# A change to a kernel

A Trainium2 kernel in raw Bass for eight cores. Each change is traced through the code before it is run; then its result is given, and at the end why.

## The inputs

From the reference program:

~~~python
kernel_name = 'mk_adj_resnorm_d1_adj_256_2a7fae'
_drawn_inputs = setup_inputs
def setup_inputs(seed: int = 0):
    np.random.seed(seed)
    _w = jnp.asarray
    def _rec_inputs():
        import jax
        import jax.numpy as jnp
        _gk = jax.random.key(seed)
        x = -0.0005207 + 1.001 * jax.random.normal(jax.random.fold_in(_gk, 1), (8, 2048, 256), jnp.float32)
        _w = (1.0 + jnp.arange(2048, dtype=jnp.float32)) ** -0.5
        _w = _w / _w.mean()
        _pij = jnp.clip(0.0078125 * _w[:, None] * _w[None, :], 0.0, 1.0)
        _a = jax.random.uniform(jax.random.fold_in(_gk, 2), (8, 2048, 2048)) < _pij
        adj = _a.astype(jnp.int32)
        return x, adj
    x, adj = _rec_inputs()
    def _L0_gnn_setup():
        import jax, jax.numpy as jnp
        import numpy as np
        B, N, D = (8, 1024, 256)
        H, HO = (4, 64)
        T = 5
        NEG = -1000000000.0
        EPS = 1e-06
        key = jax.random.key(seed)
        ks = jax.random.split(key, 6)
        nodes_embed = jax.random.normal(ks[0], (B, N, D), dtype=jnp.float32)
        node_adj = jax.random.randint(ks[1], (B, N, N), 0, T + 1)
        W = jax.random.normal(ks[2], (H, D, HO), dtype=jnp.float32) * (1.0 / np.sqrt(D))
        a_src = jax.random.normal(ks[3], (H, T, HO), dtype=jnp.float32) * 0.1
        a_dst = jax.random.normal(ks[4], (H, T, HO), dtype=jnp.float32) * 0.1
        bias = jnp.zeros((H, HO), dtype=jnp.float32)
        ln_gamma = jnp.ones((H, HO), dtype=jnp.float32)
        ln_beta = jnp.zeros((H, HO), dtype=jnp.float32)
        return {'nodes_embed': nodes_embed, 'node_adj': node_adj, 'W': W, 'a_src': a_src, 'a_dst': a_dst, 'bias': bias, 'ln_gamma': ln_gamma, 'ln_beta': ln_beta}
    _L0_gnn_all = _L0_gnn_setup()
    _L0_gnn_in = {k: v for k, v in _L0_gnn_all.items() if k in ('W', 'a_src', 'a_dst', 'bias', 'ln_gamma', 'ln_beta', )}
    del _L0_gnn_all
    return {
        "x": x,
        "adj": adj,
        "L0_gnn_W": _L0_gnn_in["W"],
        "L0_gnn_a_src": _L0_gnn_in["a_src"],
        "L0_gnn_a_dst": _L0_gnn_in["a_dst"],
        "L0_gnn_bias": _L0_gnn_in["bias"],
        "L0_gnn_ln_gamma": _L0_gnn_in["ln_gamma"],
        "L0_gnn_ln_beta": _L0_gnn_in["ln_beta"],
    }
def setup_inputs(seed=0):
    import zlib
    import numpy as np
    out = dict(_drawn_inputs(seed))
    spreads = {'L0_gnn_bias': (0.0, 0.1), 'L0_gnn_ln_gamma': (1.0, 0.2), 'L0_gnn_ln_beta': (0.0, 0.1)}
    factors = {}
    for name, (base, spread) in spreads.items():
        noise = np.random.default_rng([zlib.crc32(name.encode()), seed]).standard_normal(out[name].shape)
        drawn = base * np.exp(spread * noise) if base else spread * noise
        out[name] = jnp.asarray(drawn.astype(out[name].dtype))
    for name, factor in factors.items():
        out[name] = (out[name] * factor).astype(out[name].dtype)
    return out
~~~

## The kernel

This version passes the check below. Parts that the changes do not touch are left out, as marked.

~~~python
import numpy as np
from contextlib import ExitStack
import concourse.bass as bass
from concourse import mybir
F32 = mybir.dt.float32
F16 = mybir.dt.float16
BF16 = mybir.dt.bfloat16
F8 = mybir.dt.float8e4
U32 = mybir.dt.uint32
I32 = mybir.dt.int32
ALU = mybir.AluOpType
ACT = mybir.ActivationFunctionType
AX = mybir.AxisListType
CORES = 8
P = 128
EDGE4 = 0x38383838
NOT_EDGE4 = 0xC7C7C7C7
BIG = 2.0 ** 100
QUANTUM = 1.5 * 2.0 ** -40
SCALE = 4096.0
TINY = 2.0 ** -90
SLOPE = 0.01
EPS_HEAD = 1e-6
EPS_OUT = 1e-5
NEG = -1e9
SPAN_LIMIT = 11.0
LOW_LIMIT = 60.0
SIZE_LIMIT = 1e6
H_LIMIT = 15.9
HALVES = 2
WARM_BEATS = 80
ORDER = [(half, h) for half in range(2) for h in range(4)]
FEATURE_ORDER = list(range(8, 16)) + list(range(8))
OPERAND_ORDER = (0, 2, 1, 3)
MASK_SLOTS = 6
U_SLOTS = 4
SCORE_ROWS = 3
UNIT_STEPS = 28
OUT_STEPS = 4
FIRST_STORES = 16 * 4
class Steps:
    def __init__(self, sem):
        self.sem, self.base, self.n = sem, 0, 0
    def rebase(self, base):
        self.base, self.n = base, 0
    def chain(self, eng, ins):
        ins.then_inc(self.sem, 1)
        self.n += 1
        eng.wait_ge(self.sem, self.base + self.n)
def wait(eng, sem, value):
    if value > 0:
        eng.wait_ge(sem, value)
def adj_resnorm(nc, x, adj, x_cols, adj_cols, w, w_rows, w_cols, a_cols, a_src, a_dst, bias, gamma, beta, out):
    with nc.sbuf_tensor("flag", [1, 1], I32) as flag, nc.semaphore("y_out") as stored:
        fast_pass(nc, flag, stored, x, x_cols, adj_cols, w_rows, w_cols, a_cols, bias, gamma, beta, out)
        general_pass(nc, flag, stored, x, adj, w, a_src, a_dst, bias, gamma, beta, out)
def fast_pass(nc, flag, y_out, x, x_cols, adj_cols, w_rows, w_cols, a_cols, bias, gamma, beta, out):
    _, N, D = x.shape
    H, HO = gamma.shape
    KB = D // P
    TILES = N // P
    Q = TILES // 4
    HALF = N // HALVES
    HT = HALF // P
    UNITS = HALVES * H
    E1 = HO + 1
    SC = 2 * H
    WE = D + SC
    assert (N, D, H, HO) == (2048, 256, 4, 64) and TILES * SC == P
    TAIL = [(0, 4), (4, 4)]
    ctx = ExitStack()
    with ctx:
        def sb(name, shape, dt=F32):
            return ctx.enter_context(nc.sbuf_tensor(name, shape, dt))
        def sem(name):
            return ctx.enter_context(nc.semaphore(name))
# ... lines 77 to 83 left out
        xT = sb("xT", [P, Q, KB, 512])
        xr = xT[:].rearrange("p q k i -> p (q k i)").rearrange("p (t d) -> p t d", d=D)
# ... lines 86 to 100 left out
        betaB = sb("betaB", [P, D])
# ... lines 102 to 114 left out
        mv = sb("mv", [P, HT, 2])
        mvt = sb("mvt", [P, HT, 2])
        mvh = sb("mvh", [P, HT, 2])
        rs2 = sb("rs2", [P, HT])
        rst = sb("rst", [P, HT])
        rsh = sb("rsh", [P, HT])
        nmr = sb("nmr", [P, 2, HT])
        epsH = sb("epsH", [P, 1])
        epsO = sb("epsO", [P, 1])
# ... lines 124 to 130 left out
        acc = ctx.enter_context(nc.psum_tensor("acc", [P, 8, 512], F32))
        tiles = acc[:].rearrange("p b (t e) -> p (b t) e", t=2)
        SPREAD, MISC = 4, 6
        rows_d = nc.dram_tensor("score_rows", [P, P], F32).ap()
# ... lines 135 to 142 left out
        xr_in = [sem(f"xr_in{i}") for i in range(HALVES)]
# ... lines 144 to 173 left out
        used = sem("used")
# ... lines 175 to 177 left out
        ln1 = sem("ln1")
        res = sem("res")
        var2 = sem("var2")
        std2 = sem("std2")
        varh = sem("varh")
        stdh = sem("stdh")
        vart = sem("vart")
        stdt = sem("stdt")
        nm_done = sem("nm_done")
        y_done = sem("y_done")
        y_last = sem("y_last")
        v_step = sem("v_step")
        p_step = sem("p_step")
# ... lines 191 to 193 left out
        def words(t, i, w):
            return t[:, i:i + w].rearrange("p w i c -> p (w i c)").bitcast(U32)
        def edge_words(m, w=1):
            return words(Mt[:, m // Q], m % Q, w)
        def rows_of(t):
            return t[0].rearrange("(t p) d -> p t d", p=P)
        block = ctx.enter_context(nc.Block())
        @block.sync
        def _(sp):
            sp.dma_start(aa[:], a_cols.rearrange("i e g s -> (i e) g s")).then_inc(a_in, 16)
            for j in range(2):
                sp.dma_start(xT[:, j], x_cols[j]).then_inc(x_in[j], 16)
            sp.dma_start(We[:, :, 0:D], w_rows).then_inc(we_in, 16)
            for j in range(2, Q):
                sp.dma_start(xT[:, j], x_cols[j]).then_inc(x_in[j], 16)
            for dst, src in ((biasB, bias), (gammaB, gamma), (betaB, beta)):
                sp.dma_start(dst[:], src.rearrange("(o h) e -> o (h e)", o=1).to_broadcast([P, D])).then_inc(const_in, 16)
            sp.wait_ge(rows_set, 1)
            sp.dma_start(rows_d, rowsS[:]).then_inc(rows_out, 16)
            sp.wait_ge(rows_out, 16)
            flat = rows_d.rearrange("(h s t) p -> h s (t p)", h=H, s=2)
            def load_scores(n):
                half, h = ORDER[n]
                if n >= SCORE_ROWS:
                    sp.wait_ge(u_done, 4 * (n - SCORE_ROWS) + 4)
                src = flat[h, 0:1, half * HALF:(half + 1) * HALF]
                sp.dma_start(sB[:, n % SCORE_ROWS, :], src.to_broadcast([P, HALF])).then_inc(sB_in[n], 16)
            load_scores(2)
            load_scores(3)
            sp.wait_ge(h_full, TILES)
            sp.wait_ge(sB_full, 4)
            sp.wait_ge(x_summed, Q)
            for half in range(HALVES):
                sp.wait_ge(adj_in[2 * half + 5], 16)
                sp.dma_start(xr[:, half * HT:(half + 1) * HT, :], rows_of(x)[:, half * HT:(half + 1) * HT, :]
                             ).then_inc(xr_in[half], 16)
                load_scores(4 + half)
            for n in range(6, UNITS):
                load_scores(n)
            def store(ready, value, t0, nt):
                sp.wait_ge(ready, value)
                sp.dma_start(rows_of(out)[:, t0:t0 + nt, :], xr[:, t0:t0 + nt, :]).then_inc(y_out, 16)
            store(y_done, 1, 0, HT)
            store(y_done, 2, HT, 4)
            store(y_last, 1, HT + 4, 2)
            store(y_last, 2, HT + 6, 2)
        @block.gpsimd
        def _(pool):
            ps = Steps(p_step)
            G = nc.gpsimd
            def chain(ins):
                ps.chain(pool, ins)
            chain(G.memset(ident[:], 0.0))
            G.affine_select(out=ident[:], in_=ident[:], compare_op=ALU.not_equal, fill=1.0,
                            base=0, pattern=[[-1, P]], channel_multiplier=1).then_inc(made, 1)
            pool.wait_ge(made, 1)
            def load_edges(m):
                pool.dma_start(Mt[:, m // Q, m % Q], adj_cols[m]).then_inc(adj_in[m], 16)
            def operands(h, j, t0, nt):
                ts = slice(t0, t0 + nt)
                t = Tt[:, 0:nt]
                hi, lo = Xh[h][:, ts, 2 * E1 * j:2 * E1 * j + E1], Xh[h][:, ts, 2 * E1 * j + E1:2 * E1 * (j + 1)]
                factors = Bx[:, j, h, ts].unsqueeze(2).to_broadcast([P, nt, E1])
                chain(G.tensor_tensor(t, hx[:, ts, h, :], factors, ALU.mult))
                chain(G.tensor_scalar(hi, t, 1.0, 0.0, ALU.mult, ALU.add))
                return G.tensor_tensor(lo, t, hi, ALU.subtract)
            def residual_in(half):
                pool.wait_ge(xr_in[half], 16)
                for t in range(half * HT, (half + 1) * HT, 2):
                    v = xr[:, t:t + 2, :]
                    chain(G.tensor_tensor(v, v, betaB[:].unsqueeze(1).to_broadcast([P, 2, D]), ALU.add))
            def head_apply(n):
                half, h = ORDER[n]
                shape = [P, HT, HO]
                pool.wait_ge(ln1, n + 1)
                v = hx[:, half * HT:(half + 1) * HT, h, 0:HO]
                y = xr[:, half * HT:(half + 1) * HT, h * HO:(h + 1) * HO]
                chain(G.tensor_tensor(v, v, mv1[:, n, :, 0:1].to_broadcast(shape), ALU.subtract))
                chain(G.tensor_tensor(v, v, rs1[:, n].unsqueeze(2).to_broadcast(shape), ALU.mult))
                chain(G.tensor_tensor(v, v, gammaB[:, h * HO:(h + 1) * HO].unsqueeze(1).to_broadcast(shape), ALU.mult))
                G.tensor_tensor(y, y, v, ALU.add).then_inc(res, 1)
            pool.wait_ge(x_in[2], 16)
            for m in range(4):
                load_edges(m)
            pool.wait_ge(bx_done, 1)
            for i, q in enumerate(OPERAND_ORDER):
                pool.wait_ge(h_out, FEATURE_ORDER.index(4 * q + 3) + 1)
                chain(operands(0, 0, 4 * q, 4))
                operands(0, 1, 4 * q, 4).then_inc(x_prep0, 1)
                pool.wait_ge(x_prep0, i + 1)
            for h in range(1, H):
                for g in range(2):
                    if h < 3:
                        load_edges(2 + 2 * h + g)
                    chain(operands(h, 0, 8 * g, 8))
                    operands(h, 1, 8 * g, 8).then_inc(x_prep, 1)
                    pool.wait_ge(x_prep, 2 * (h - 1) + g + 1)
            pool.wait_ge(const_in, 16 * 3)
            residual_in(0)
            for n in range(4):
                head_apply(n)
            residual_in(1)
            for n in range(4, UNITS - 1):
                head_apply(n)
        @block.scalar
        def _(act):
            act.dma_start(wc[:], w_cols).then_inc(w_in, 16)
            def sum_features(j):
                act.wait_ge(x_in[j], 16)
                junk = Gm[:, j].rearrange("p i c -> p (i c)").bitcast(F32).rearrange("p (k i) -> p k i", k=KB)
                for kb in range(KB):
                    last = nc.scalar.activation(junk[:, kb], xT[:, j, kb, :], ACT.Copy,
                                                accum_out=xpart[:, kb, j:j + 1])
                last.then_inc(x_summed, 1)
            def compare(n, q):
                h, k = ORDER[n][1], 4 * n + q
                if n == 0:
                    act.wait_ge(d_done, q + 1)
                if q == 0:
                    if n < 2:
                        act.wait_ge(sB_set, 2 * n + 2)
                    else:
                        act.wait_ge(sB_in[n], 16)
                wait(act, gl_done, k + 1 - U_SLOTS)
                for c in range(4):
                    last = nc.scalar.activation(Us[:, q, :, c], sB[:, n % SCORE_ROWS, :], ACT.Relu,
                                                bias=dpos[:, h, 4 * q + c:4 * q + c + 1], scale=BIG, saturate=False)
                last.then_inc(u_done, 1)
            def deviation(src, dst, src_sem, dst_sem, value, eps):
                act.wait_ge(src_sem, value)
                nc.scalar.activation(dst, src, ACT.Sqrt, bias=eps[:, 0:1], scale=1.0).then_inc(dst_sem, 1)
            def head_deviation(n):
                deviation(mv1[:, n, :, 1], rs1[:, n], var1, std1, n + 1, epsH)
            def normalise(half, t0, nt, rs, value):
                act.wait_ge(nm_done, value)
                for t in range(t0, t0 + nt):
                    v = xr[:, half * HT + t, :]
                    last = nc.scalar.activation(v, v, ACT.Identity, bias=nmr[:, half, t:t + 1], scale=rs[:, t:t + 1])
                last.then_inc(y_done, 1)
            act.wait_ge(dset, 1)
            nc.scalar.activation(primed[:], epsH[:], ACT.Exp)
            for j in range(Q - 1):
                sum_features(j)
            for n in range(UNITS):
                for q in range(Q):
                    compare(n, q)
                    if (n, q) == (0, 0):
                        sum_features(Q - 1)
                    if (n, q) == (0, 2):
                        act.wait_ge(dd_done, 1)
                        for dst, src, scale in ((Bx[:, 0], dd[:], 1.0), (Bx[:, 1], dd[:], SLOPE), (rowf[:], sm[:], SLOPE - 1.0)):
                            nc.scalar.activation(dst, src, ACT.Exp, scale=scale).then_inc(exp_done, 1)
                    if 2 <= n < 7 and q == 3:
                        head_deviation(n - 2)
                    if (n, q) == (7, 2):
                        head_deviation(5)
                        deviation(mv[:, :, 1], rs2[:], var2, std2, 1, epsO)
            head_deviation(6)
            normalise(0, 0, HT, rs2, 1)
            for g, (t0, nt) in enumerate(TAIL):
                deviation(mvh[:, t0:t0 + nt, 1], rsh[:, t0:t0 + nt], varh, stdh, g + 1, epsH)
                deviation(mvt[:, t0:t0 + nt, 1], rst[:, t0:t0 + nt], vart, stdt, g + 1, epsO)
                if g == 0:
                    normalise(1, t0, nt, rst, 2)
        @block.tensor
        def _(pe):
            pe.wait_ge(ones_set, 1)
            for _ in range(WARM_BEATS):
                nc.tensor.matmul(acc[:, MISC + 1, 0:P], ones[:], ones[:], start=True, stop=True)
            pe.wait_ge(w_in, 16)
# ... lines 364 to 371 left out
            def spread_scores(h, c):
                pe.wait_ge(x_in[c], 16)
                for kb in range(KB):
                    w = We[:, kb, D + 2 * h:D + 2 * h + 1].to_broadcast([P, P])
                    last = nc.tensor.matmul(acc[:, SPREAD + c, :], w, xT[:, c, kb, :], start=(kb == 0), stop=(kb == KB - 1))
                last.then_inc(sB_full, 1)
# ... lines 378 to 384 left out
            def project(i):
                t = FEATURE_ORDER[i]
                cols = WE if t >= HT else D
                wait(pe, h_out, i - 3)
                pe.wait_ge(x_in[t // 4], 16)
                for kb in range(KB):
                    last = nc.tensor.matmul(acc[:, i % 4, 0:cols], xT[:, t // 4, kb, t % 4 * P:(t % 4 + 1) * P],
                                            We[:, kb, 0:cols], start=(kb == 0), stop=(kb == KB - 1))
                last.then_inc(h_full, 1)
# ... lines 394 to 406 left out
            nc.tensor.matmul(acc[:, MISC, 256:256 + 2 * SC], mx[:].to_broadcast([2 * SC, P]), ident[0:2 * SC, 0:2 * SC],
                             start=True, stop=True).then_inc(mx_spread, 1)
            project(10)
            project(11)
# ... lines 411 to 417 left out
                                        start=(kb == 0), stop=(kb == KB - 1))
            last.then_inc(mean_full, 1)
            for i in range(12, TILES):
                project(i)
            pe.wait_ge(h_out, TILES)
            pe.wait_ge(hs_done, 1)
            def sums(n, q):
                h, k = ORDER[n][1], 4 * n + q
                pe.wait_ge(gl_done, k + 1)
                if n == 0:
                    pe.wait_ge(x_prep0, max(OPERAND_ORDER.index(i) for i in range(q + 1)) + 1)
                elif n < H and q % 2 == 0:
                    pe.wait_ge(x_prep, 2 * (h - 1) + q // 2 + 1)
                if (n, q) == (1, 0):
                    pe.wait_ge(sB_set, 4)
                if q == 0:
                    wait(pe, acc_free, n - 1)
                for t in range(HT):
                    to = tiles[:, 8 * (n % 2) + t]
                    for c in range(4):
                        upper, lower = (m[:, k % MASK_SLOTS, t * P:(t + 1) * P, c] for m in (Gm, Lm))
                        v = Xh[h][:, 4 * q + c]
                        first = q == 0 and c == 0 and t % 2 == 0
                        nc.tensor.matmul(to[:, 0:E1], upper, v[:, 0:E1], start=first, stop=False, skip_group_check=True)
                        nc.tensor.matmul(to[:, 0:E1], upper, v[:, E1:2 * E1], start=False, stop=False, skip_group_check=True)
                        nc.tensor.matmul(to[:, E1:2 * E1], lower, v[:, 2 * E1:3 * E1], start=False, stop=False,
                                         skip_group_check=True)
                        last = nc.tensor.matmul(to[:, E1:2 * E1], lower, v[:, 3 * E1:4 * E1], start=False,
                                                stop=(q == Q - 1 and c == 3), skip_group_check=True)
                    if q == Q - 1:
                        last = nc.tensor.matmul(to[:, 0:E1], ones[:], hs[:, h, :], start=False, stop=True, skip_group_check=True)
                    if t % 4 == 3:
                        last.then_inc(used, 1)
            for n in range(UNITS):
                for q in range(Q):
                    sums(n, q)
            pe.wait_ge(flag_in, 1)
            pe.wait_ge(acc_free, UNITS - 1)
            nc.tensor.matmul(acc[0:1, 0, 0:1], guard[:, 0:1], guard[:, 1:2], start=True, stop=True).then_inc(flag_sum, 1)
        @block.vector
        def _(dve):
            vs = Steps(v_step)
            V = nc.vector
            def chain(ins):
                vs.chain(dve, ins)
            def take_scores(q):
                dve.wait_ge(s_full, q + 1)
                src = acc[:, MISC + q % 2, 0:4 * SC].rearrange("p (t h s) -> p h s t", t=4, h=H)
                V.tensor_scalar(sd[:, :, :, 4 * q:4 * q + 4], src, QUANTUM, QUANTUM, ALU.add, ALU.subtract).then_inc(s_out, 1)
                dve.wait_ge(s_out, q + 1)
                positions(q)
            def take_spread(h):
                for c in range(2):
                    dve.wait_ge(sB_full, 2 * h + c + 1)
                    V.tensor_scalar(sB[:, h, 512 * c:512 * (c + 1)], acc[:, SPREAD + c, :], QUANTUM, QUANTUM,
                                    ALU.add, ALU.subtract).then_inc(sB_set, 1)
            def positions(q):
                V.tensor_scalar(dpos[:, :, 4 * q:4 * q + 4], sd[:, :, 1, 4 * q:4 * q + 4], BIG, None, ALU.mult).then_inc(d_done, 1)
            def take_features(i):
# ... lines 477 to 482 left out
                last.then_inc(h_out, 1)
            def masks(n, q, w=2):
                m, k = ORDER[n][0] * Q + q, 4 * n + q
                slot = k % MASK_SLOTS
                for i in range(w):
                    dve.wait_ge(adj_in[m + i], 16)
                wait(dve, used, 2 * (k + w - 1 - MASK_SLOTS) + 2)
                dve.wait_ge(u_done, k + w)
                u = words(Us, q, w)
                V.tensor_tensor(words(Gm, slot, w), u, edge_words(m, w), ALU.bitwise_and)
                V.scalar_tensor_tensor(words(Lm, slot, w), u, 0xFFFFFFFF, edge_words(m, w), ALU.bitwise_xor,
                                       ALU.bitwise_and).then_inc(gl_done, w)
            def look(m):
                dve.wait_ge(adj_in[m], 16)
                chain(V.tensor_tensor(seen[:], edge_words(0) if m == 1 else seen[:], edge_words(m), ALU.bitwise_or))
            def evacuate(n, t0, nt):
                half, h = ORDER[n]
                a = tiles[:, 8 * (n % 2) + t0:8 * (n % 2) + t0 + nt]
                factors = rowf[:, h, half * HT + t0:half * HT + t0 + nt].unsqueeze(2).to_broadcast([P, nt, E1])
                w = low[:, t0:t0 + nt]
                dve.wait_ge(used, 8 * n + 6 + (t0 + nt) // 4)
                chain(V.tensor_tensor(w, a[:, :, E1:2 * E1], factors, ALU.mult))
                chain(V.tensor_tensor(a[:, :, 0:E1], a[:, :, 0:E1], w, ALU.add))
            def finish(n, t0, nt):
                half, h = ORDER[n]
                a = tiles[:, 8 * (n % 2) + t0:8 * (n % 2) + t0 + nt]
                v, r = a[:, :, 0:HO], rd[:, t0:t0 + nt]
                chain(V.reciprocal(r, a[:, :, HO]))
                chain(V.tensor_tensor(v, v, r.unsqueeze(2).to_broadcast([P, nt, HO]), ALU.mult))
                chain(V.tensor_tensor(v, v, biasB[:, h * HO:(h + 1) * HO].unsqueeze(1).to_broadcast([P, nt, HO]), ALU.add))
                dst = hx[:, half * HT + t0:half * HT + t0 + nt, h, 0:HO]
                last = V.scalar_tensor_tensor(dst, v, 0.0, dst, ALU.max, ALU.add)
                if n < UNITS - 1:
                    last.then_inc(acc_free, 1)
                    dve.wait_ge(acc_free, n + 1)
                else:
                    chain(last)
            def unit(n):
                evacuate(n, 0, HT)
                if n == 0:
                    dve.wait_ge(const_in, 16 * 3)
                finish(n, 0, HT)
            def head_stats(n):
                half, h = ORDER[n]
                for t in range(HT):
                    last = V.bn_stats(st[:, t, :], hx[:, half * HT + t, h, 0:HO])
                chain(last)
                for t in range(HT):
                    last = V.bn_aggr(mv1[:, n, t, :], st[:, t, :])
                last.then_inc(var1, 1)
            def head_factors(n):
                dve.wait_ge(std1, n + 1)
                V.reciprocal(rs1[:, n], rs1[:, n]).then_inc(ln1, 1)
            def out_stats(half, t0, nt, i, cols):
                for t in range(t0, t0 + nt):
                    last = V.bn_stats(st2[:, t, 6 * i:6 * i + 6], xr[:, half * HT + t, cols])
                chain(last)
            def out_variance(t0, nt, parts, m, var_sem, value):
                for t in range(t0, t0 + nt):
                    last = V.bn_aggr(m[:, t, :], st2[:, t, 0:6 * parts])
                last.then_inc(var_sem, 1)
                dve.wait_ge(var_sem, value)
            def out_factors(half, t0, nt, m, rs, std_sem, value):
                dve.wait_ge(std_sem, value)
                r = rs[:, t0:t0 + nt]
                chain(V.reciprocal(r, r))
                V.scalar_tensor_tensor(nmr[:, half, t0:t0 + nt], m[:, t0:t0 + nt, 0], -1.0, r, ALU.mult, ALU.mult
                                       ).then_inc(nm_done, 1)
            def largest(i, t0, nt):
                V.tensor_reduce(guard[:, 12 + i:13 + i], hx[:, t0:t0 + nt, :, 0:HO], AX.XYZ, ALU.max, apply_absolute_value=True)
# ... lines 553 to 558 left out
            def mean_first():
                dve.wait_ge(mean_full, 1)
                chain(V.tensor_scalar(hf[:, :, 0:HO], acc[:, MISC + 1, 0:D].rearrange("p (h e) -> p h e", h=H), TINY, None, ALU.mult))
                chain(V.tensor_copy(hpart[:], hf[:]))
            def mean_rest(i):
                chain(V.scalar_tensor_tensor(hf[:], hpart[:], place[:, i:i + 1], hf[:], ALU.mult, ALU.add))
                if i == 0:
                    chain(V.tensor_copy(hpart[:], hf[:]))
                else:
                    V.tensor_scalar(hs[:], hf[:], place[:, 2:3], None, ALU.mult).then_inc(hs_done, 1)
            def score_guard():
                V.tensor_tensor(guard[:, 4:8], mmb[:, 1:SC:2], mmb[:, SC + 1:2 * SC:2], ALU.add)
                chain(V.tensor_tensor(guard[:, 8:12], mmb[:, SC:2 * SC:2], mmb[:, 1:SC:2], ALU.subtract))
                V.tensor_reduce(viol[:, 3:4], guard[:, 12:15], AX.X, ALU.max)
                V.tensor_reduce(viol[:, 0:1], guard[:, 4:8], AX.X, ALU.max)
                V.tensor_reduce(viol[:, 1:2], guard[:, 8:12], AX.X, ALU.max)
                chain(V.tensor_reduce(viol[:, 2:3], mmb[:], AX.X, ALU.max))
                for i, limit in enumerate((SPAN_LIMIT, LOW_LIMIT, SIZE_LIMIT, H_LIMIT)):
                    last = V.tensor_scalar(viol[:, i:i + 1], viol[:, i:i + 1], limit, None, ALU.is_gt)
                chain(last)
            def edge_guard():
                chain(V.tensor_scalar(seen[:], seen[:], NOT_EDGE4, None, ALU.bitwise_and))
                chain(V.tensor_reduce(guard[:, 3:4], seen[:], AX.X, ALU.max))
                chain(V.tensor_scalar(guard[:, 3:4], guard[:, 3:4], 0.0, None, ALU.is_gt))
                chain(V.tensor_reduce(guard[:, 0:1], viol[:], AX.X, ALU.max))
                V.tensor_tensor(guard[:, 0:1], guard[:, 0:1], guard[:, 3:4], ALU.max).then_inc(flag_in, 1)
# ... lines 585 to 607 left out
            dve.wait_ge(x_summed, Q)
            V.tensor_reduce(xtot[:], xpart[:], AX.X, ALU.add).then_inc(xtot_done, 1)
            dve.wait_ge(xtot_done, 1)
            take_features(4)
# ... lines 612 to 618 left out
            V.tensor_reduce(pm[:, 0:SC], view, AX.X, ALU.max)
            V.tensor_reduce(pm[:, SC:2 * SC], view, AX.X, ALU.min, negate=True).then_inc(pm_done, 1)
            take_features(8)
            dve.wait_ge(pm_turned, 1)
# ... lines 623 to 629 left out
            V.tensor_tensor(dd[:], sd[:, :, 1, :], top, ALU.subtract)
            V.tensor_tensor(sm[:], sd[:, :, 0, :], top, ALU.add).then_inc(dd_done, 1)
            take_features(10)
            dve.wait_ge(exp_done, 2)
# ... lines 634 to 646 left out
            dve.wait_ge(h_out, TILES)
            largest(0, 0, 4)
            largest(1, 4, 4)
            largest(2, HT, HT)
            dve.wait_ge(exp_done, 3)
            for n in range(1, UNITS):
                if n >= 3:
                    head_factors(n - 3)
                masks(n, 0)
                if n == 1:
                    look(1)
                if n == 2:
                    score_guard()
                    look(2)
                if n == 3:
                    look(4)
                if n == 4:
                    look(6)
                if n == 7:
                    head_factors(5)
                    unit(6)
                    head_stats(6)
                masks(n, 2)
                if n < 7:
                    unit(n - 1)
                    head_stats(n - 1)
                if n == 2:
                    look(3)
                if n == 3:
                    look(5)
                if n == 4:
                    look(7)
                    edge_guard()
                if n == 6:
                    dve.wait_ge(res, 4)
                    out_stats(0, 0, HT, 0, slice(0, D))
                    out_variance(0, HT, 1, mv, var2, 1)
            head_factors(6)
            n, h = UNITS - 1, H - 1
            out_factors(0, 0, HT, mv, rs2, std2, 1)
            dve.wait_ge(res, 7)
            out_stats(1, 0, HT, 0, slice(0, h * HO))
            g_last = gammaB[:, h * HO:(h + 1) * HO]
            for g, (t0, nt) in enumerate(TAIL):
                ts = range(t0, t0 + nt)
                evacuate(n, t0, nt)
                finish(n, t0, nt)
                for t in ts:
                    last = V.bn_stats(st[:, t, :], hx[:, HT + t, h, 0:HO])
                chain(last)
                for t in ts:
                    last = V.bn_aggr(mvh[:, t, :], st[:, t, :])
                last.then_inc(varh, 1)
                dve.wait_ge(varh, g + 1)
                for t in ts:
                    v = hx[:, HT + t, h, 0:HO]
                    last = V.scalar_tensor_tensor(v, v, mvh[:, t, 0:1], g_last, ALU.subtract, ALU.mult)
                chain(last)
                dve.wait_ge(stdh, g + 1)
                chain(V.reciprocal(rsh[:, t0:t0 + nt], rsh[:, t0:t0 + nt]))
                for t in ts:
                    y = xr[:, HT + t, h * HO:(h + 1) * HO]
                    last = V.scalar_tensor_tensor(y, hx[:, HT + t, h, 0:HO], rsh[:, t:t + 1], y, ALU.mult, ALU.add)
                chain(last)
                out_stats(1, t0, nt, 1, slice(h * HO, D))
                out_variance(t0, nt, 2, mvt, vart, g + 1)
                out_factors(1, t0, nt, mvt, rst, stdt, g + 1)
            dve.wait_ge(nm_done, 1 + len(TAIL))
            for t in ts:
                v = xr[:, HT + t, :]
                last = V.tensor_scalar(v, v, rst[:, t:t + 1], nmr[:, 1, t:t + 1], ALU.mult, ALU.add)
                if t % 2 == 1:
                    last.then_inc(y_last, 1)
            dve.wait_ge(flag_sum, 1)
            V.tensor_copy(flag[:], acc[0:1, 0, 0:1]).then_inc(flag_set, 1)
def general_pass(nc, flag, stored, x, adj, w, a_src, a_dst, bias, gamma, beta, out):
    NB, N, D = x.shape
    H, _, HO = w.shape
    TY = a_src.shape[1]
    KB = D // P
    TILES = N // P
    ES = 2 * TY
    SC = H * ES
    ctx = ExitStack()
    with ctx:
        def sb(name, shape, dt=F32):
            return ctx.enter_context(nc.sbuf_tensor("g_" + name, shape, dt))
        def psum(name, shape):
            return ctx.enter_context(nc.psum_tensor("g_" + name, shape, F32))
        def sem(name):
            return ctx.enter_context(nc.semaphore("g_" + name))
# ... lines 738 to 749 left out
        xT = sb("xT", [P, KB, P])
# ... lines 751 to 757 left out
        betaB = sb("betaB", [P, D])
# ... lines 759 to 766 left out
        mv = sb("mv", [P, 2])
# ... lines 768 to 772 left out
        rows_d = nc.dram_tensor("all_score_rows", [SC, N], F32).ap()
        const_in, x_in, adj_in, ed_in, xr_in = (sem(n) for n in ("const_in", "x_in", "adj_in", "ed_in", "xr_in"))
# ... lines 775 to 792 left out
        y_done = sem("y_done")
# ... lines 794 to 796 left out
        def settled(eng):
            eng.sem_inc(settled_at, 1)
        def tile_of(t, b, r):
            return t[b, r * P:(r + 1) * P]
        def units(b, unit):
            for h in range(H):
                for r in range(TILES):
                    unit(b * (H * TILES) + (r + h * TILES), h, r)
        block = ctx.enter_context(nc.Block())
        @block.sync
        def _(sp):
            with sp.If(sp.value_load(flag[0:1, 0:1]) != 0):
                sp.wait_ge(stored, FIRST_STORES)
                for kb in range(KB):
                    sp.dma_start(Wf[:, kb], w[:, kb * P:(kb + 1) * P, :].rearrange("h p e -> p h e")
                                 ).then_inc(const_in, 16)
                for h in range(H):
                    for s, a in enumerate((a_src, a_dst)):
                        at = h * ES + s * TY
                        sp.dma_start(aa[at:at + TY, :], a[h]).then_inc(const_in, 16)
                for dst, src in ((gammaB, gamma), (betaB, beta), (biasB, bias)):
                    sp.dma_start(dst[:], src.rearrange("(o h) e -> o (h e)", o=1).to_broadcast([P, D])
                                 ).then_inc(const_in, 16)
                sp.sem_inc(rows_free, 1)
                for b in range(NB):
                    for t in range(TILES):
                        v = b * TILES + t
                        sp.wait_ge(x_turned, v + 1)
                        settled(sp)
                        sp.dma_start(xin[:], tile_of(x, b, t)).then_inc(x_in, 16)
                    sp.wait_ge(h_taken, (b + 1) * TILES + 1)
                    sp.dma_start(rows_d, rows[:]).then_inc(rows_out, 16)
                    sp.wait_ge(rows_out, (b + 1) * 16)
                    sp.sem_inc(rows_free, 1)
                    for h in range(H):
                        sp.wait_ge(w_done, b * (H * TILES) + (h * TILES + 1))
                        src = rows_d[h * ES + TY:(h + 1) * ES].rearrange("(o t) n -> o (t n)", o=1)
                        sp.dma_start(dB[:].rearrange("p t n -> p (t n)"), src.to_broadcast([P, TY * N])).then_inc(ed_in, 16)
                        for r in range(TILES):
                            sp.wait_ge(adj_taken, b * (H * TILES) + (r + h * TILES) + 1)
                            settled(sp)
                            sp.dma_start(adjI[:], tile_of(adj, b, r)).then_inc(adj_in, 16)
                    for r in range(TILES):
                        v = b * TILES + r
                        sp.wait_ge(x_turned, (b + 1) * TILES + 1)
                        settled(sp)
                        sp.dma_start(xin[:], tile_of(x, b, r)).then_inc(xr_in, 16)
                        sp.wait_ge(y_done, v + 1)
                        settled(sp)
                        sp.dma_start(tile_of(out, b, r), y[:]).then_inc(y_out, 16)
                        sp.wait_ge(y_out, (v + 1) * 16)
                        settled(sp)
                sp.wait_ge(y_out, NB * TILES * 16)
            sp.wait_ge(stored, FIRST_STORES)
            sp.nop()
        @block.gpsimd
        def _(pool):
            with pool.If(pool.value_load(flag[0:1, 0:1]) != 0):
                pool.wait_ge(stored, FIRST_STORES)
                nc.gpsimd.memset(ident[:], 0.0)
                nc.gpsimd.memset(mhalf[:], -0.5).then_inc(start_step, 1)
                pool.wait_ge(start_step, 1)
                nc.gpsimd.affine_select(out=ident[:], in_=ident[:], compare_op=ALU.not_equal, fill=1.0,
                                        base=0, pattern=[[-1, P]], channel_multiplier=1).then_inc(made, 1)
                pool.wait_ge(made, 1)
                def rstd(index, src_sem, dst_sem):
                    pool.wait_ge(src_sem, index + 1)
                    nc.gpsimd.tensor_tensor(rs[:], vv[:], mhalf[:], ALU.pow).then_inc(dst_sem, 1)
                for b in range(NB):
                    units(b, lambda u, h, r: rstd(u, var_done, rs_done))
                    for r in range(TILES):
                        rstd(b * TILES + r, var2_done, rs2_done)
            pool.nop()
        @block.scalar
        def _(act):
            with act.If(act.value_load(flag[0:1, 0:1]) != 0):
                act.wait_ge(stored, FIRST_STORES)
                def unit(u, h, r):
                    act.wait_ge(w_done, u + 2)
                    nc.scalar.activation(prob[:], wt[:], ACT.Exp, bias=nmax[:, 0:1], scale=1.0,
                                         accum_out=den[:, 0:1]).then_inc(p_done, 1)
                    act.wait_ge(pt_full, u + 1)
                    nc.scalar.copy(probT[:], tr[:].rearrange("p b i -> p (b i)")).then_inc(pt_out, 1)
                for b in range(NB):
                    units(b, unit)
            act.nop()
        @block.tensor
        def _(pe):
            with pe.If(pe.value_load(flag[0:1, 0:1]) != 0):
                pe.wait_ge(stored, FIRST_STORES)
                pe.sem_inc(x_turned, 1)
                pe.wait_ge(made, 1)
                pe.wait_ge(const_in, 16 * (KB + 2 * H + 3))
                for kb in range(KB):
                    for h in range(H):
                        nc.tensor.transpose(tr[0:HO, kb, h * P:(h + 1) * P], Wf[:, kb, h, :], ident[:])
                nc.tensor.transpose(tr[0:HO, KB, 0:SC], aa[:], ident[0:SC, 0:SC]).then_inc(w_turned, 1)
                pe.wait_ge(w_taken, 1)
                for kb in range(KB):
                    for h in range(H):
                        at = kb * SC + h * ES
                        last = nc.tensor.matmul(pr[:, 0, at:at + ES], wT[:, kb, h * P:(h + 1) * P],
                                                aT[:, h * ES:(h + 1) * ES], start=True, stop=True)
                last.then_inc(we_full, 1)
                pe.wait_ge(we_done, 1)
                def project(v):
                    pe.wait_ge(x_in, (v + 1) * 16)
                    for kb in range(KB):
                        last = nc.tensor.transpose(tr[:, 0, kb * P:(kb + 1) * P], xin[:, kb * P:(kb + 1) * P], ident[:])
                    last.then_inc(x_turned, 1)
                    pe.wait_ge(xT_done, v + 1)
                    for kb in range(KB):
                        flags = dict(start=(kb == 0), stop=(kb == KB - 1))
                        nc.tensor.matmul(pr[:, 0, 0:D], xT[:, kb], Wf[:, kb].rearrange("p h e -> p (h e)"), **flags)
                    for kb in range(KB):
                        flags = dict(start=(kb == 0), stop=(kb == KB - 1))
                        nc.tensor.matmul(pr[:, 1, 0:SC], xT[:, kb], Ws[:, kb], **flags)
                    for kb in range(KB):
                        flags = dict(start=(kb == 0), stop=(kb == KB - 1))
                        last = nc.tensor.matmul(ao[0:SC, 0:P], Ws[:, kb], xT[:, kb], **flags)
                    last.then_inc(h_full, 1)
                def unit(u, h, r):
                    pe.wait_ge(p_done, u + 1)
                    for t in range(TILES):
                        last = nc.tensor.transpose(tr[:, t // 4, t % 4 * P:(t % 4 + 1) * P], prob[:, t * P:(t + 1) * P], ident[:])
                    last.then_inc(pt_full, 1)
                    pe.wait_ge(pt_out, u + 1)
                    for t in range(TILES):
                        last = nc.tensor.matmul(ao[:, 0:HO], probT[:, t * P:(t + 1) * P], hx[:, t, h, :],
                                                start=(t == 0), stop=(t == TILES - 1))
                    last.then_inc(o_full, 1)
                for b in range(NB):
                    for t in range(TILES):
                        pe.wait_ge(h_taken, b * TILES + t + 1)
                        project(b * TILES + t)
                    units(b, unit)
            pe.nop()
        @block.vector
        def _(dve):
            V = nc.vector
# ... lines 937 to 952 left out
                def unit(s, u, h, r):
                    dve.wait_ge(adj_in, (u + 1) * 16)
                    V.tensor_copy(adjF[:], adjI[:]).then_inc(adj_taken, 1)
                    s.chain(dve, V.tensor_copy(es[:], sc[:, bass.ds(r, 1), h * ES:h * ES + TY].rearrange("p o t -> p (o t)")))
                    dve.wait_ge(adj_taken, u + 2)
                    for t in range(TY):
                        to = wt if t == 0 else part
                        s.chain(dve, V.tensor_scalar(part[:], dB[:, t, :], es[:, t:t + 1], None, ALU.add))
                        s.chain(dve, V.scalar_tensor_tensor(to[:], adjF[:], t + 1.0, part[:], ALU.is_equal, ALU.mult))
                        if t:
                            s.chain(dve, V.tensor_tensor(wt[:], wt[:], part[:], ALU.add))
                    s.chain(dve, V.scalar_tensor_tensor(wt[:], wt[:], SLOPE, wt[:], ALU.mult, ALU.max))
                    s.chain(dve, V.tensor_scalar(part[:], adjF[:], 0.0, NEG, ALU.is_equal, ALU.mult))
                    s.chain(dve, V.tensor_tensor(wt[:], wt[:], part[:], ALU.add))
                    V.tensor_reduce(nmax[:], wt[:], AX.X, ALU.max, negate=True).then_inc(w_done, 1)
                    dve.wait_ge(o_full, u + 1)
                    s.chain(dve, V.reciprocal(den[:], den[:]))
                    s.chain(dve, V.tensor_scalar(o[:], ao[:, 0:HO], den[:, 0:1], None, ALU.mult))
                    s.chain(dve, V.tensor_tensor(o[:], o[:], biasB[:, h * HO:(h + 1) * HO], ALU.add))
                    s.chain(dve, V.tensor_scalar(o[:], o[:], 0.0, None, ALU.max))
                    own = hx[:, bass.ds(r, 1), h, :].rearrange("p o e -> p (o e)")
                    s.chain(dve, V.tensor_tensor(o[:], o[:], own, ALU.add))
                    norm(s, o, HO, EPS_HEAD, u, var_done, rs_done)
                    s.chain(dve, V.tensor_tensor(o[:], o[:], gammaB[:, h * HO:(h + 1) * HO], ALU.mult))
                    dst = ho[:, bass.ds(r, 1), h * HO:(h + 1) * HO].rearrange("p o e -> p (o e)")
                    s.chain(dve, V.tensor_tensor(dst, o[:], betaB[:, h * HO:(h + 1) * HO], ALU.add))
                    assert s.n == UNIT_STEPS, s.n
# ... lines 980 to 1011 left out
def build_program(nc, shapes):
    args = [nc.dram_tensor(name, shape, dt, kind="ExternalInput").ap() for name, (shape, dt) in shapes.items()]
    out = nc.dram_tensor("out", shapes["x"][0], F32, kind="ExternalOutput").ap()
    adj_resnorm(nc, *args, out)
def kernel(x, adj, L0_gnn_W, L0_gnn_a_src, L0_gnn_a_dst, L0_gnn_bias, L0_gnn_ln_gamma, L0_gnn_ln_beta):
# ... lines 1017 to 1019 left out
    _, N, D = x.shape
    H, _, HO = w.shape
    KB, HALF = D // P, N // HALVES
    Q = N // (4 * P)
# ... lines 1024 to 1036 left out
    res = run_bass_kernel_spmd(nc, maps, core_ids=list(range(CORES)))
    return np.concatenate([res.results[c]["out"] for c in range(CORES)], axis=0)
~~~

## The check

Each version is built for the chip and then run in the instruction-level simulator with its race detector on. The run must end, and the outputs must be finite and agree with the reference within bounds. A version can fail by a data race, a semaphore race, a deadlock, NaN or inf, wrong values, a read of memory that it has not written, or a refusal by the build. The simulator fills memory that was never written with NaN and refuses most reads of bytes that still belong to an earlier tile.

## Change 1, to the kernel above

~~~diff
--- before.py
+++ after.py
@@ -197,7 +197,7 @@
             return words(Mt[:, m // Q], m % Q, w)
         def rows_of(t):
             return t[0].rearrange("(t p) d -> p t d", p=P)
-        block = ctx.enter_context(nc.Block())
+        block = ctx.enter_context(nc.Block(no_gpsimd_drain=True))
         @block.sync
         def _(sp):
             sp.dma_start(aa[:], a_cols.rearrange("i e g s -> (i e) g s")).then_inc(a_in, 16)
@@ -236,7 +236,7 @@
             store(y_done, 1, 0, HT)
             store(y_done, 2, HT, 4)
             store(y_last, 1, HT + 4, 2)
-            store(y_last, 2, HT + 6, 2)
+            store(y_done, 3, HT + 6, 2)
         @block.gpsimd
         def _(pool):
             ps = Steps(p_step)
@@ -257,15 +257,19 @@
                 chain(G.tensor_tensor(t, hx[:, ts, h, :], factors, ALU.mult))
                 chain(G.tensor_scalar(hi, t, 1.0, 0.0, ALU.mult, ALU.add))
                 return G.tensor_tensor(lo, t, hi, ALU.subtract)
-            def residual_in(half):
-                pool.wait_ge(xr_in[half], 16)
-                for t in range(half * HT, (half + 1) * HT, 2):
-                    v = xr[:, t:t + 2, :]
-                    chain(G.tensor_tensor(v, v, betaB[:].unsqueeze(1).to_broadcast([P, 2, D]), ALU.add))
+            def shift(n):
+                half, h = ORDER[n]
+                cols = slice(h * HO, (h + 1) * HO)
+                y = xr[:, half * HT:(half + 1) * HT, cols]
+                chain(G.tensor_tensor(y, y, betaB[:, cols].unsqueeze(1).to_broadcast([P, HT, HO]), ALU.add))
             def head_apply(n):
                 half, h = ORDER[n]
                 shape = [P, HT, HO]
+                pool.wait_ge(xr_in[half], 16)
                 pool.wait_ge(ln1, n + 1)
+                if n == 4:
+                    shift(UNITS - 1)
+                shift(n)
                 v = hx[:, half * HT:(half + 1) * HT, h, 0:HO]
                 y = xr[:, half * HT:(half + 1) * HT, h * HO:(h + 1) * HO]
                 chain(G.tensor_tensor(v, v, mv1[:, n, :, 0:1].to_broadcast(shape), ALU.subtract))
@@ -289,11 +293,7 @@
                     operands(h, 1, 8 * g, 8).then_inc(x_prep, 1)
                     pool.wait_ge(x_prep, 2 * (h - 1) + g + 1)
             pool.wait_ge(const_in, 16 * 3)
-            residual_in(0)
-            for n in range(4):
-                head_apply(n)
-            residual_in(1)
-            for n in range(4, UNITS - 1):
+            for n in range(UNITS - 1):
                 head_apply(n)
         @block.scalar
         def _(act):
@@ -329,7 +329,7 @@
                 for t in range(t0, t0 + nt):
                     v = xr[:, half * HT + t, :]
                     last = nc.scalar.activation(v, v, ACT.Identity, bias=nmr[:, half, t:t + 1], scale=rs[:, t:t + 1])
-                last.then_inc(y_done, 1)
+                return last
             act.wait_ge(dset, 1)
             nc.scalar.activation(primed[:], epsH[:], ACT.Exp)
             for j in range(Q - 1):
@@ -345,16 +345,17 @@
                             nc.scalar.activation(dst, src, ACT.Exp, scale=scale).then_inc(exp_done, 1)
                     if 2 <= n < 7 and q == 3:
                         head_deviation(n - 2)
-                    if (n, q) == (7, 2):
-                        head_deviation(5)
-                        deviation(mv[:, :, 1], rs2[:], var2, std2, 1, epsO)
+            head_deviation(5)
             head_deviation(6)
-            normalise(0, 0, HT, rs2, 1)
-            for g, (t0, nt) in enumerate(TAIL):
-                deviation(mvh[:, t0:t0 + nt, 1], rsh[:, t0:t0 + nt], varh, stdh, g + 1, epsH)
-                deviation(mvt[:, t0:t0 + nt, 1], rst[:, t0:t0 + nt], vart, stdt, g + 1, epsO)
-                if g == 0:
-                    normalise(1, t0, nt, rst, 2)
+            deviation(mv[:, :, 1], rs2[:], var2, std2, 1, epsO)
+            deviation(mvh[:, 0:4, 1], rsh[:, 0:4], varh, stdh, 1, epsH)
+            normalise(0, 0, 6, rs2, 1)
+            deviation(mvt[:, 0:4, 1], rst[:, 0:4], vart, stdt, 1, epsO)
+            normalise(0, 6, 2, rs2, 1).then_inc(y_done, 1)
+            normalise(1, 0, 4, rst, 2).then_inc(y_done, 1)
+            deviation(mvh[:, 4:8, 1], rsh[:, 4:8], varh, stdh, 2, epsH)
+            deviation(mvt[:, 4:8, 1], rst[:, 4:8], vart, stdt, 2, epsO)
+            normalise(1, 6, 2, rst, 3).then_inc(y_done, 1)
         @block.tensor
         def _(pe):
             pe.wait_ge(ones_set, 1)
@@ -421,7 +422,7 @@
                 project(i)
             pe.wait_ge(h_out, TILES)
             pe.wait_ge(hs_done, 1)
-            def sums(n, q):
+            def sums(n, q, tiles_of=range(HT)):
                 h, k = ORDER[n][1], 4 * n + q
                 pe.wait_ge(gl_done, k + 1)
                 if n == 0:
@@ -432,7 +433,7 @@
                     pe.wait_ge(sB_set, 4)
                 if q == 0:
                     wait(pe, acc_free, n - 1)
-                for t in range(HT):
+                for t in tiles_of:
                     to = tiles[:, 8 * (n % 2) + t]
                     for c in range(4):
                         upper, lower = (m[:, k % MASK_SLOTS, t * P:(t + 1) * P, c] for m in (Gm, Lm))
@@ -448,9 +449,14 @@
                         last = nc.tensor.matmul(to[:, 0:E1], ones[:], hs[:, h, :], start=False, stop=True, skip_group_check=True)
                     if t % 4 == 3:
                         last.then_inc(used, 1)
-            for n in range(UNITS):
+            for n in range(UNITS - 1):
                 for q in range(Q):
                     sums(n, q)
+            for q in range(2):
+                sums(UNITS - 1, q)
+            for t0, nt in TAIL:
+                for q in range(2, Q):
+                    sums(UNITS - 1, q, range(t0, t0 + nt))
             pe.wait_ge(flag_in, 1)
             pe.wait_ge(acc_free, UNITS - 1)
             nc.tensor.matmul(acc[0:1, 0, 0:1], guard[:, 0:1], guard[:, 1:2], start=True, stop=True).then_inc(flag_sum, 1)
@@ -500,7 +506,7 @@
                 a = tiles[:, 8 * (n % 2) + t0:8 * (n % 2) + t0 + nt]
                 factors = rowf[:, h, half * HT + t0:half * HT + t0 + nt].unsqueeze(2).to_broadcast([P, nt, E1])
                 w = low[:, t0:t0 + nt]
-                dve.wait_ge(used, 8 * n + 6 + (t0 + nt) // 4)
+                dve.wait_ge(used, 8 * n + (8 if t0 + nt == HT else 6))
                 chain(V.tensor_tensor(w, a[:, :, E1:2 * E1], factors, ALU.mult))
                 chain(V.tensor_tensor(a[:, :, 0:E1], a[:, :, 0:E1], w, ALU.add))
             def finish(n, t0, nt):
@@ -650,47 +656,39 @@
             largest(2, HT, HT)
             dve.wait_ge(exp_done, 3)
             for n in range(1, UNITS):
-                if n >= 3:
-                    head_factors(n - 3)
                 masks(n, 0)
                 if n == 1:
                     look(1)
                 if n == 2:
                     score_guard()
                     look(2)
+                    look(3)
+                masks(n, 2)
+                if n == 2:
+                    look(4)
+                    look(5)
                 if n == 3:
-                    look(4)
-                if n == 4:
                     look(6)
-                if n == 7:
-                    head_factors(5)
-                    unit(6)
-                    head_stats(6)
-                masks(n, 2)
-                if n < 7:
-                    unit(n - 1)
-                    head_stats(n - 1)
-                if n == 2:
-                    look(3)
-                if n == 3:
-                    look(5)
-                if n == 4:
                     look(7)
                     edge_guard()
-                if n == 6:
-                    dve.wait_ge(res, 4)
-                    out_stats(0, 0, HT, 0, slice(0, D))
-                    out_variance(0, HT, 1, mv, var2, 1)
+                if n >= 2:
+                    head_factors(n - 2)
+                unit(n - 1)
+                head_stats(n - 1)
+            dve.wait_ge(res, 4)
+            out_stats(0, 0, HT, 0, slice(0, D))
             head_factors(6)
+            out_variance(0, HT, 1, mv, var2, 1)
             n, h = UNITS - 1, H - 1
-            out_factors(0, 0, HT, mv, rs2, std2, 1)
-            dve.wait_ge(res, 7)
-            out_stats(1, 0, HT, 0, slice(0, h * HO))
             g_last = gammaB[:, h * HO:(h + 1) * HO]
             for g, (t0, nt) in enumerate(TAIL):
                 ts = range(t0, t0 + nt)
                 evacuate(n, t0, nt)
+                if g == 1:
+                    out_factors(1, 0, t0, mvt, rst, stdt, 1)
                 finish(n, t0, nt)
+                if g == 0:
+                    out_factors(0, 0, HT, mv, rs2, std2, 1)
                 for t in ts:
                     last = V.bn_stats(st[:, t, :], hx[:, HT + t, h, 0:HO])
                 chain(last)
@@ -704,19 +702,23 @@
                 chain(last)
                 dve.wait_ge(stdh, g + 1)
                 chain(V.reciprocal(rsh[:, t0:t0 + nt], rsh[:, t0:t0 + nt]))
+                if g == 0:
+                    dve.wait_ge(res, 5)
                 for t in ts:
                     y = xr[:, HT + t, h * HO:(h + 1) * HO]
                     last = V.scalar_tensor_tensor(y, hx[:, HT + t, h, 0:HO], rsh[:, t:t + 1], y, ALU.mult, ALU.add)
                 chain(last)
+                if g == 0:
+                    dve.wait_ge(res, 7)
+                out_stats(1, t0, nt, 0, slice(0, h * HO))
                 out_stats(1, t0, nt, 1, slice(h * HO, D))
                 out_variance(t0, nt, 2, mvt, vart, g + 1)
-                out_factors(1, t0, nt, mvt, rst, stdt, g + 1)
-            dve.wait_ge(nm_done, 1 + len(TAIL))
-            for t in ts:
+            out_factors(1, t0, nt, mvt, rst, stdt, 2)
+            dve.wait_ge(nm_done, 3)
+            for t in range(4, 6):
                 v = xr[:, HT + t, :]
                 last = V.tensor_scalar(v, v, rst[:, t:t + 1], nmr[:, 1, t:t + 1], ALU.mult, ALU.add)
-                if t % 2 == 1:
-                    last.then_inc(y_last, 1)
+            last.then_inc(y_last, 1)
             dve.wait_ge(flag_sum, 1)
             V.tensor_copy(flag[:], acc[0:1, 0, 0:1]).then_inc(flag_set, 1)
 def general_pass(nc, flag, stored, x, adj, w, a_src, a_dst, bias, gamma, beta, out):
~~~

### Trace

1. The diff, hunk by hunk.
 - `nc.Block(no_gpsimd_drain=True)` on the fast pass.
 - SP: the last store waits `y_done` 3 instead of `y_last` 2.
 - Pool: `residual_in` becomes `shift(n)`, per head, writing `xr` columns; `shift(7)` runs at n == 4.
 - ACT: `normalise` returns its last instruction; the deviations and normalisations are reordered after the compare loop.
 - PE: `sums` takes a tile range, and unit 7 runs q = 2, 3 in two groups of four tiles.
 - DVE: the `used` threshold in `evacuate`, the loop order, the tail order, and a single `y_last` increment.

2. The drain flag. What could Pool still have in flight at the block's end? Its last work is `head_apply(6)`, whose final add carries `.then_inc(res, 1)`, and DVE runs `dve.wait_ge(res, 7)`. Earlier Pool operations wait on their own steps, apart from the adds that signal `res` 1 to 6, and those precede on Pool the compute instruction that signals `res` 7. Pool's edge DMAs signal `adj_in[m]`, and all eight values are waited on by `masks` and `look`. So DVE cannot reach its `flag[:]` write before Pool's compute and loads have landed. The reuse of `xr` by the second pass sits behind `wait_ge(stored, FIRST_STORES)`. The Trainium skill does not say what else the option does; nothing printed relies on the drain for Pool's data.

3. Store counts. `y_done` increments come from `normalise(0, 6, 2)` (1), `normalise(1, 0, 4)` (2) and `normalise(1, 6, 2)` (3). `y_last` gets one, after tiles 4 and 5 of half 1. The waits are 1, 2, `y_last` 1, and 3. The ranges are tiles 0–7, 8–11, 12–13 and 14–15. Four stores give 64 = `16 * 4`. Does `y_done` 1 cover tiles 0–5, whose instructions carry no increment? They precede on ACT, whose queue the Trainium skill's PSUM page gives as strict FIFO, and the signal is on the later compute instruction. Covered.

4. PE counts. A full unit gives 8 increments of `used`. Unit 7 starts at 56: q = 0 → 58, q = 1 → 60, then tiles 0–3 at q = 2 → 61 and q = 3 → 62, then tiles 4–7 → 63, 64. `evacuate(7, 0, 4)` waits 56 + 6 = 62, and `evacuate(7, 4, 4)` waits 64. For n < 7 the call has t0 + nt = 8, giving 8n + 8. All match.

5. Banks. Could DVE meet PE in one bank at the tail? Unit 7 uses `tiles[:, 8 + t]`: tiles 0–3 are banks 4, 5 and tiles 4–7 are banks 6, 7. At 62 PE has finished banks 4, 5 and writes only 6, 7. The start flag is set only at q == 0 on even tiles, so the split clears no sums. The flag matmul writes bank 0 after `acc_free` 7, when unit 6 has left banks 0–3. In the loop, `unit(n - 1)` and sums of unit n are in opposite bank halves.

6. Mask slots with both `masks` ahead of `unit`. `masks(n, 0)` waits `used` 8n − 8 and `masks(n, 2)` waits 8n − 4. For n = 1 these are 0 and 4; for n = 4, 24 and 28; for n = 7, 48 and 52. Value 8n − 4 needs `sums(n-1, 1)`, and `sums(n-1, 0)` needs `acc_free` n − 2, which is unit n − 3, done in iteration n − 2. At n = 4: unit 1, done in iteration 2. At n = 7: `sums(6, 0)` needs 5, reached by unit 4 in iteration 5. No cycle. No `masks` follows unit 7's reordered sums, so the changed increment order misleads nobody.

7. ACT against DVE in the loop. `compare(n, 3)` waits `gl_done` 4n, given by `masks(n-1, 2)`. Then `head_deviation(n-2)` waits `var1` n − 1, from `head_stats(n-2)` in iteration n − 1. `head_factors(n-2)` waits `std1` n − 1. At n = 2: `var1` 1 from iteration 1, `std1` 1. At n = 7: `head_deviation(5)` runs after `compare(7, 3)`, needs `var1` 6 from iteration 6, and gives `std1` 6. Only `masks(6, 2)` is needed for `gl_done` 28. Closed.

8. Scores and edges. `look(4)`, `look(5)` at n = 2 and `look(6)`, `look(7)` at n = 3 wait for edges Pool issues at h = 1, 2; Pool gets there on `bx_done`, `h_out` and its own `x_prep`, none from this loop. `look` chains on `seen`, m = 1 remains first, and all of 2..7 appear once. `edge_guard` follows `score_guard`, so `viol` is written. SP's `load_scores(4)` waits `u_done` 8, an earlier unit.

9. Pool's shift. Who orders `xr`? `pool.wait_ge(xr_in[half], 16)` precedes it, and `const_in` covers `betaB`. The operand shape is [128, 8, 64] on both sides, all SBUF. Each shift is chained before the add into the same columns. `head_apply(n)` for n = 0..3 covers the columns of half 0; 4..6 plus `shift(7)` cover half 1. Beta is added once per element.
 DVE's use of the last head's columns waits `res` 5, and `shift(7)` was completed before `head_apply(4)` could signal that. Columns 0–191 are read only after `res` 7. Pool's progress needs `ln1` 7, issued by `head_factors(6)` before the tail. No cycle.

10. The end of DVE and ACT together. DVE: `res` 4, `out_stats(0)`, `head_factors(6)` on `std1` 7, `var2`. ACT: deviations 5, 6, then `var2`, matching. DVE evacuates and finishes group 0, then `out_factors(0)` on `std2` 1 gives `nm_done` 1, then `varh` 1 and waits `stdh` 1. ACT gives `stdh` 1 before `normalise(0, 0, 6)`, so DVE continues to `vart` 1. ACT gives `stdt` 1, and DVE, after evacuating group 1, runs `out_factors(1, 0, 4, …, 1)`: `nm_done` 2. ACT normalises tiles 0–3 of half 1, then answers `varh` 2 and `vart` 2. DVE's final factors wait `stdt` 2 and give `nm_done` 3. Both then proceed.

11. Scratch reuse. `st2` is rewritten for half 1 after `dve.wait_ge(var_sem, value)` closed half 0's aggregation. `st` in the tail follows `head_stats(6)`, whose completion is implied by `std1` 7. `mvt[:, 4:8]` is disjoint from the first group's entries. Tail statistics are taken over 192 and 64 columns, as two parts each, now per group; every tile's two slots are written in its own group before `bn_aggr`. ACT's tiles 6, 7 and DVE's tiles 4, 5 are disjoint, and DVE waits `nm_done` 3 before reading its own `nmr`.

12. Left-out lines set up the first unit; the diff does not touch them. The removed `y_last` 2 and earlier `res` 7 wait each have a replacement. The riskiest access is DVE evacuating banks 4, 5 while PE fills 6, 7; `8 * n + (8 if t0 + nt == HT else 6)` closes it exactly. What remains open is the block option's unseen effect. The forecast is a pass.

Verdict before the run: it passes the check (chance of passing: 86 in 100).

### Result

The version passed the check. It also gave the right result on a Trainium2 chip.

## Why change 1 passed

A near version failed with a data race:

~~~text
RaceCondition: Single-core race (core 0)
READ(xT) without proper synchronization with prior op WRITE(xT) which is Pool instruction #96, but this READ is only synchronized with Pool instructions through #95.
Prior Instruction I-279 :  PL TensorTensor wait:S[ln1]>=5 out=[dt.float32@xT_set+2240:[[4096, 128], [256, 8], [1, 64]]] in=[dt.float32@xT_set+2240:[[4096, 128], [256, 8], [1, 64]], dt.float32@betaB_set+192:[[256, 128], [0, 8], [1, 64]]] op=AluOpType.add  update:S[p_step]++1
[cut]
~~~

From that version to this one:

~~~diff
--- before.py
+++ after.py
@@ -703,4 +703,6 @@
                 dve.wait_ge(stdh, g + 1)
                 chain(V.reciprocal(rsh[:, t0:t0 + nt], rsh[:, t0:t0 + nt]))
+                if g == 0:
+                    dve.wait_ge(res, 5)
                 for t in ts:
                     y = xr[:, HT + t, h * HO:(h + 1) * HO]
~~~

The place that the near version broke is the last head's columns of half 1. The change moves their beta addition from `residual_in(1)` into `shift(UNITS - 1)`, run by Pool at `n == 4`. It also moves `dve.wait_ge(res, 7)`, which stood before the tail, to after the tail's first read and write of those columns.

What keeps it right is `if g == 0: dve.wait_ge(res, 5)`. The fifth `res` comes from `head_apply(4)`, whose chained steps put `shift(7)` before it. Group 1 needs no wait of its own.

The near version lacks only these two lines. Its message names Pool's add with `wait:S[ln1]>=5` and output at `xT_set+2240`; 2240 = 8 × 256 + 192, so tile 8, column 192: `shift(7)`. The cut message does not name the reader; it is likely the `V.scalar_tensor_tensor(y, …)` at t = 0. "Only synchronized through #95" fits the earlier `res` 4, likely signalled by instruction #95.

The deciding rule comes from the code and the message: DVE's latest wait must cover Pool's write. The skill's overview says engines run in parallel and only semaphores order them. In the earlier kernel `res` 7 before the tail protected these lines.

The trace in hindsight. Step 9 decided it: it tied "DVE's use of the last head's columns waits `res` 5" to `shift(7)` finishing before `head_apply(4)` signals. The near version's message shows that this wait is needed.

Recounted: `used` 58, 60, 61, 62, 63, 64 in unit 7; mask waits 8n − 8 and 8n − 4; `gl_done` 28; four stores giving 64; `nm_done` 1, 2, 3.

Step 12 singled out the evacuation of banks 4, 5 as riskiest, though the near failure lies in step 9's place. The doubt about `no_gpsimd_drain=True` in steps 2 and 12 rested on unprinted builder behaviour; the simulator accepts it here, and the chip run gave the right result.

To carry over. When an elementwise update moves to a later point on one engine and a wide wait on another engine is pushed later too, find the first access to each column range and check that a wait covering that range's last writer still stands before it.
